# A change to a kernel

A Trainium2 kernel in raw Bass. Each change is traced through the code before it is run; then its result is given, and at the end why.

## The inputs

From the reference program:

~~~python
kernel_name = 'mk_decoder_preln_d2_seqx_r8_2ca469'
~~~

The reference program's inputs, by name, type and shape:

~~~text
x: float32 [8, 256, 256]
ctx_2048: float32 [8, 64, 256]
mask_BxSx4224_bf0: bool [8, 256, 528]
L0_attn_wq: float32 [256, 256]
L0_attn_bq: float32 [256]
L0_attn_wk: float32 [256, 256]
L0_attn_bk: float32 [256]
L0_attn_wv: float32 [256, 256]
L0_attn_bv: float32 [256]
L0_attn_wo: float32 [256, 256]
L0_attn_bo: float32 [256]
L0_xattn_wq: float32 [256, 256]
L0_xattn_wk: float32 [256, 256]
L0_xattn_wv: float32 [256, 256]
L0_xattn_wo: float32 [256, 256]
L0_ffn_router_weight: float32 [8, 256]
L0_ffn_w_in: float32 [8, 1024, 256]
L0_ffn_w_out: float32 [8, 256, 512]
L0_ffn_bias: float32 [256]
L1_attn_Wq: float32 [16, 256, 16]
L1_attn_bq: float32 [16, 16]
L1_attn_Wk: float32 [4, 256, 16]
L1_attn_bk: float32 [4, 16]
L1_attn_Wv: float32 [4, 256, 16]
L1_attn_bv: float32 [4, 16]
L1_xattn_Wq: float32 [256, 256]
L1_xattn_bq: float32 [256]
L1_xattn_Wkv: float32 [256, 512]
L1_xattn_bkv: float32 [512]
L1_xattn_Wp: float32 [256, 256]
L1_xattn_bp: float32 [256]
L1_ffn_w_router: float32 [256, 16]
L1_ffn_we1: float32 [16, 256, 128]
L1_ffn_we3: float32 [16, 256, 128]
L1_ffn_we2: float32 [16, 128, 256]
L1_ffn_ws1: float32 [256, 512]
L1_ffn_ws3: float32 [256, 512]
L1_ffn_ws2: float32 [512, 256]
~~~

## The kernel

This version passes the check below. Parts that the changes do not touch are left out, as marked.

~~~python
from contextlib import ExitStack
import numpy as np
import concourse.bass as bass
from concourse import mybir
F32 = mybir.dt.float32
BF = mybir.dt.bfloat16
I32 = mybir.dt.int32
ALU = mybir.AluOpType
ACT = mybir.ActivationFunctionType
AX = mybir.AxisListType.X
MAGIC = 12582912.0
BIG = 3.0e38
LN255 = float(np.log(255.0))
B, S, D, H, T = 8, 256, 256, 16, 16
class Signals:
# ... lines 16 to 20 left out
    def up(self, kind, *ix, by=1):
        if kind not in self.sem:
            self.sem[kind] = self.ctx.enter_context(self.nc.semaphore("s_" + kind))
        n = self.count.get(kind, 0) + by
        self.count[kind] = n
        if self.building:
            assert self.value[(kind, *ix)] == n, (kind, ix)
        else:
            assert (kind, *ix) not in self.value, (kind, ix)
            self.value[(kind, *ix)] = n
        return self.sem[kind], by
    def landing(self, kind, *ix):
        return self.up(kind, *ix, by=16)
    def at(self, kind, *ix):
        if any(type(i) is int and i < 0 for i in ix):
            return None
        if not self.building:
            return None
        return kind, self.value[(kind, *ix)]
class Queue:
    def __init__(self, e, sig, own):
        self.e, self.sig, self.seen, self.own, self.n = e, sig, {}, own, 0
    def wait_ge(self, *events):
        for ev in events:
            if ev is None:
                continue
            kind, v = ev
            if self.seen.get(kind, 0) < v:
                self.seen[kind] = v
                self.e.wait_ge(self.sig.sem[kind], v)
    def step(self):
        self.n += 1
        return self.sig.up(self.own, self.n)
    def chain(self):
        return self.sig.at(self.own, self.n) if self.n else None
class Tally:
    def same(self, *a, **k):
# ... lines 58 to 64 stand in the diff
    def __init__(self, sig):
        self.sig, self.of = sig, {}
        self.restart()
    def restart(self):
        self.until, self.turn = [[] for _ in range(8)], {}
    def take(self, ring, key, until):
        n = self.turn.get(ring, 0)
        self.turn[ring] = n + 1
        b = ring[n % len(ring)]
        before, self.until[b] = self.until[b], until
        self.of[key] = b
        return b, [self.sig.at(*k) for k in before]
def bc(ap, dim, n):
    shape = list(ap.shape)
    ix = tuple(slice(None) for _ in range(dim)) + (None,)
    return ap[ix].to_broadcast(shape[:dim] + [n] + shape[dim:])
# ... lines 81 to 93 left out
def decoder(nc, I, out):
    with ExitStack() as ctx:
        sig = Signals(nc, ctx)
        up, landing, at = sig.up, sig.landing, sig.at
        banks = Banks(sig)
        def sb(name, shape, dt=F32):
            return ctx.enter_context(nc.sbuf_tensor(name, shape, dt))
        PS = [ctx.enter_context(nc.psum_tensor(f"ps{i}", [128, 512], F32)) for i in range(8)]
        PB = [p[:, :].bitcast(BF) for p in PS]
        x = sb("x", [128, T, D])
        xnT = sb("xnT", [128, 2, T * 128])
        xn = sb("xn", [128, 2, D])
        st = sb("st", [128, T, 6])
        mv = sb("mv", [128, T, 2])
        ve = sb("ve", [128, T])
        rstd = sb("rstd", [128, T])
        half = sb("half", [128, 1])
        upb = sb("upb", [128, 128], BF)
        oneb = sb("oneb", [128, 128], BF)
        slotc = sb("slotc", [128, 1])
# ... lines 114 to 120 stand in the diff
        ctxNw = sb("ctxN", [128, 8 * D])
        ctxV, ctxQ = ctxNw[:, 0:1024].rearrange("p (c d) -> p c d", c=4), halves(ctxNw[:, 1024:2048])
        work = sb("work", [128, 9700])
        SM = sb("SM", [128, 5392])
        RS = 2048 + 128
        NROW = 16 * RS + 128
        XS = nc.dram_tensor("xs_scratch", (NROW, D), F32, kind="Internal").ap()
        YS = nc.dram_tensor("ys_scratch", (79 * 128, D), F32, kind="Internal").ap()
        small = Work(SM, 0, 5136)
        w_att = [halves(small(1536)), halves(W[:, 18464:19232])]
        b_qk = [small(4), W[:, 19232:19235]]
        b_v = [small(256), W[:, 19235:19299]]
# ... lines 133 to 135 left out
        win0, wout0 = halves(W[:, 0:16384]), W[:, 16384:24576]
        we13, we2 = halves(W[:, 0:8192]), W[:, 8192:12288]
        ws13, ws2 = halves(W[:, 12288:14336]), W[:, 14336:15360].rearrange("p (c n) -> p c n", c=4)
        w_r1 = halves(W[:, 15360:15392])
        o = 15392
        wq1, wkv, wp1 = halves(W[:, o:o + 512]), halves(W[:, o + 512:o + 1536]), halves(W[:, o + 1536:o + 2048])
        bq1, bkv, bp1 = W[:, o + 2048:o + 2304], W[:, o + 2304:o + 2816], W[:, o + 2816:o + 3072]
        zt256, sloti = SM[:, 5136:5392], work[:, 9364:9365].bitcast(I32)
        xall = [work[:, 5604:9700].rearrange("p (t n) -> p t n", t=T), W[:, 19616:23712].rearrange("p (t n) -> p t n", t=T)]
        Lg = [work[:, 5476:5604].rearrange("p (t n) -> p t n", t=T), ctxNw[:, 1608:1864].rearrange("p (t n) -> p t n", t=T)]
        kM = SM[:, 0:4096].bitcast(BF).rearrange("p (h n) -> p h n", h=H)
        Vq = ctxNw[:, 1024:1536].bitcast(BF).rearrange("p (c n) -> p c n", c=4)
        sv = ctxNw[:, 1536:1540]
        def rows_of(name):
            return I[name].rearrange("(k p) n -> p k n", p=128)
        def spread(name):
            v = I[name]
            return bass.AP(v.tensor, v.offset, [[0, 128]] + [list(p) for p in v.ap])
        def pair_mms(q, out_, pairs, start=True):
            n = len(pairs)
            for i, (l, r) in enumerate(pairs):
                mm = q.e.matmul(out_, l, r, start=start and i == 0, stop=i == n - 1, skip_group_check=True)
# ... lines 158 to 179 left out
        def ln_norm1(q, s, t, base=()):
# ... lines 181 to 183 left out
            q.wait_ge(at("rstd", s, t), at("ve", s, t), *base)
# ... lines 185 to 189 left out
        def ln_pow(q, s, p):
            for t in (2 * p, 2 * p + 1):
                ln_pow1(q, s, t)
        def ln_norm(q, s, p, base=()):
            for t in (2 * p, 2 * p + 1):
                ln_norm1(q, s, t, base)
# ... lines 196 to 224 left out
        def ends(s):
            if s == 0:
                return []
            if s == 1:
                return [at("x_a0", T - 1), at("f1t", 0, B - 1, 1), at("ps2", 0, B - 1, 3, 2), at("pv", 0, B - 1, 3),
# ... lines 230 to 234 left out
            if s == 4:
                return [at("x_a1", T - 1), at("f1t", 1, B - 1, 1), at("ps2", 1, B - 1, 3, 2), at("pv", 1, B - 1, 3)]
            return [at("x_c1", T - 1), at("c1_s", T - 1, H - 1), at("c1_ot", T - 1), at("c1_o", T - 1)]
        def y_stored(L):
            NT, NY = ((39, 2), (79, 4))[L]
# ... lines 240 to 245 left out
        class Attention:
            def __init__(self, L):
                self.L = L
                wk = Work(work, 0, 9364)
                wb, wc = (Work(W, 12288, 24576), None) if L == 0 else (Work(W, 19616, 24576), Work(W, 4096, 8192))
                self.NK = NK = 16 if L == 0 else 4
                self.per, self.KR = H // NK, 128 if L == 0 else 64
                if L == 0:
                    qk = [wb(2048) for _ in range(6)]
                    self.qw, self.kw = qk[0:3], qk[3:6]
                else:
                    self.qw, self.kw = [wb(2048), wb(2048), wc(2048)], [wb(512), wc(512), wc(512)]
                self.qs = [v.bitcast(BF).rearrange("p (h n) -> p h n", h=H) for v in self.qw]
                self.ks = [v.bitcast(BF).rearrange("p (h n) -> p h n", h=NK) for v in self.kw]
                self.NA = 102 if L == 0 else 96
                self.NB = self.NA + 3
                self.MT = [2, 2 if L == 0 else 1]
                self.MP = [128, 128 if L == 0 else 64]
                self.part = [[wk(128 * m, BF) for _ in range(3)] for m in self.MT]
                self.rf = [aux[:, 512 * w:512 * w + 256 * m] for w, m in enumerate(self.MT)]
                self.V4 = [wk(NK * 64).rearrange("p (j h d) -> p j h d", j=2, d=32) for _ in range(2)]
                self.m = wk(32).rearrange("p (j h) -> p j h", j=2)
                self.mr = wk(32).rearrange("p (j h) -> p j h", j=2)
                self.NPw = wk(128, BF).rearrange("p (j n) -> p j n", j=2)
                self.NP = self.NPw[:, :, 0:48].rearrange("p j (c h) -> p j c h", c=3)
                self.mT = wk(128, BF)
                self.PT = [wk(512) for _ in range(6)]
                self.OT = wk(1024).rearrange("p (g n) -> p g n", g=4)
                self.rc = [wk(16) for _ in range(2)]
                self.On = [wk(256) for _ in range(2)]
                self.OnT = [halves(wk(256)) if L == 0 else None for _ in range(2)]
                self.DQ = nc.dram_tensor(f"q_parts{L}", (2, 3, 128, 512), BF, kind="Internal").ap()
                self.DK = nc.dram_tensor(f"k_parts{L}", (2, 3, self.KR, 512 if L == 0 else 256), BF, kind="Internal").ap()
                self.rp, self.rs, self.r2, self.ro = (0, 1, 6), (2, 3), (4, 5), (7,)
                self.ln = 0 if L == 0 else 3
                self.base = lambda: ends(0 if L == 0 else 3)
# ... lines 282 to 284 left out
            def kinds(self, g, kind):
                return ([4 * g + 2 * kind, 4 * g + 2 * kind + 1], 256, 0) if kind < 2 else ([4 * g + i for i in range(4)], 128, 1)
            def pt(self, b, g, kind):
                return self.PT[(12 * b + 3 * g + kind) % 6]
# ... lines 289 to 291 left out
            def next_ln(self, i):
                return (self.ln, i + 3) if i + 3 < B else (self.ln + 1, i + 2 - B) if B - 2 <= i < B else None
# ... lines 294 to 310 left out
            def pe_scores(self, q, b, u):
                L, qs, ks, NA = self.L, self.qs[b % 3], self.ks[b % 3], self.NA
                j, h0, n, w = self.group(u)
                bk, free = banks.take(self.rs, ("s1", L, b, u), [("mx", L, b, u)])
                q.wait_ge(at("stack", L, b, 5), at("rows", L, 2), at("consts", "all"), *free)
                for i in range(n):
                    h = h0 + i
                    q.e.matmul(PS[bk][:, w * i:w * i + w], qs[0:NA, h, 128 * j:128 * j + 128], ks[0:NA, h // self.per, 0:w],
                               start=i == 0, stop=False, skip_group_check=True)
                ov = PS[bk][:, :].rearrange("p (i n) -> p i n", i=n)
                q.e.matmul(ov[:, :, w - 128:w], idb[:, :], bc(maskQ[:, :], 1, n), start=False, stop=True,
                           skip_group_check=True).then_inc(*up("s1", L, b, u))
            def pe_fold(self, q, b):
                L = self.L
                bk, free = banks.take(self.rp, ("fold", L, b), [("mT", L, b)])
                q.wait_ge(at("NP", L, b), *free)
                for j in range(2):
                    mm = q.e.transpose(PB[bk][:, 128 * j:128 * j + 128], self.NPw[:, j, :], idb[:, :])
                mm.then_inc(*up("fold", L, b))
            def pe_attend_s(self, q, b, g, kind):
                L, qs, ks, NB = self.L, self.qs[b % 3], self.ks[b % 3], self.NB
                bk, free = banks.take(self.r2, ("ps2", L, b, g, kind), [("exp", L, b, g, kind)])
# ... lines 333 to 343 stand in the diff
                    bk, free = banks.take(self.ro, ("pv", L, b, g // 2), [("OT", L, b, g + 1)])
                    q.wait_ge(*free)
# ... lines 346 to 355 stand in the diff
                mm.then_inc(*up("pv", L, b, g))
            def pe_fin1(self, q, b, j):
                L = self.L
                bk, free = banks.take(self.rp, ("f1t", L, b, j), [("On", L, b, j)])
                q.wait_ge(at("OT", L, b, 3), *free)
                for g in range(4):
                    mm = q.e.transpose(PS[bk][:, 128 * g:128 * g + 128], self.OT[:, g, 128 * j:128 * j + 128], idf[:, :])
# ... lines 363 to 373 left out
            def tensor(self, q):
# ... lines 375 to 377 left out
                for i in range(-2, B + 1):
# ... lines 379 to 400 left out
                    for u in range(12):
# ... lines 402 to 411 left out
                        if u == 7 and self.next_ln(i):
                            ln_turn(q, *self.next_ln(i), rp)
# ... lines 414 to 430 left out
            def dve_v(self, q, b):
                L, n = self.L, 16 * self.NK
                q.wait_ge(at("vv", L, b), at("ones", L), at("pv", L, b - 2, 3), *self.w_in())
                ps = PS[banks.of["vv", L, b]][:, 0:2 * n].rearrange("p (j h d) -> p j h d", j=2, d=16)
                q.e.tensor_tensor(self.V4[b % 2][:, :, :, 0:16], ps, bc(heads(b_v[L], 16), 1, 2), ALU.add).then_inc(*up("V", L, b))
            def dve_max(self, q, b, u):
                L = self.L
                j, h0, n, w = self.group(u)
                q.wait_ge(at("s1", L, b, u), *self.base())
                ov = PS[banks.of["s1", L, b, u]][:, :].rearrange("p (i n) -> p i n", i=n)
                q.e.tensor_reduce(self.m[:, j, h0:h0 + n], ov, AX, ALU.max).then_inc(*up("mx", L, b, u))
# ... lines 442 to 451 left out
            def dve_fin1(self, q, b, j):
                L, e = self.L, q.e
                ov = heads(PS[banks.of["f1t", L, b, j]][:, :], 32)
                q.wait_ge(at("f1t", L, b, j), *self.base())
                e.reciprocal(self.rc[j], ov[:, :, 16]).then_inc(*q.step())
                q.wait_ge(q.chain(), at("f2t", b - 1, j) if L == 0 else at("x_a1", 2 * b - 2 + j))
                e.tensor_tensor(heads(self.On[j], 16), ov[:, :, 0:16], bc(self.rc[j], 2, 16), ALU.mult).then_inc(*up("On", L, b, j))
# ... lines 459 to 462 left out
            def vector(self, q):
# ... lines 464 to 470 left out
                q.wait_ge(*self.base())
                e.memset(self.NPw, 0.0).then_inc(*q.step())
                for i in range(-2, B + 1):
# ... lines 474 to 496 left out
                    for u in range(12):
                        if n and u < 8:
                            self.dve_max(q, i + 1, u + 4)
                        if u == 2 and self.next_ln(i):
                            s, p = self.next_ln(i)
# ... lines 502 to 505 left out
                        if u == 5 and self.next_ln(i):
                            ln_norm(q, *self.next_ln(i))
# ... lines 508 to 513 left out
            def act_hi(self, q, b, w):
                L, P = self.L, self.MP[w]
                q.wait_ge(at("qk", L, b, w), at("wr", L, b - 1, 1), *self.w_in(), *self.base())
# ... lines 517 to 526 left out
            def act_mT(self, q, b):
                L = self.L
                q.wait_ge(at("fold", L, b), at("mrow", L, b - 1, 2), *self.base())
                q.e.copy(self.mT[0:48, :], PB[banks.of["fold", L, b]][0:48, 0:256]).then_inc(*up("mT", L, b))
            def act_exp(self, q, b, g, kind):
                L, n = self.L, 4 * b + g - 2
                q.wait_ge(at("ps2", L, b, g, kind), at("pv", L, n // 4, n % 4), *self.base())
                q.e.activation(self.pt(b, g, kind), PS[banks.of["ps2", L, b, g, kind]][:, :], ACT.Exp, scale=0.25).then_inc(
                    *up("exp", L, b, g, kind))
            def act_out(self, q, b, g):
                L = self.L
                q.wait_ge(at("pv", L, b, g), at("f1t", L, b - 1, 1), *self.base())
# ... lines 539 to 543 left out
            def scalar(self, q):
# ... lines 545 to 547 left out
                for i in range(-2, B + 1):
# ... lines 549 to 557 left out
                    for u in range(12):
                        if b:
                            self.act_exp(q, i, u // 3, u % 3)
                        if f and L == 0 and u in (2, 3):
                            self.act_fin2(q, i - 1, u - 2)
                        if b and u == 9:
                            self.act_out(q, i, 1)
                        if u == 8 and self.next_ln(i):
                            ln_copy(q, *self.next_ln(i))
                        self.beside(i, u, kv)
# ... lines 568 to 573 stand in the diff
                    q.wait_ge(at("On", 1, b, j), at("x_e", 0, t, 1), at("xn", 3, t))
                    q.e.tensor_tensor(x[:, t, :], x[:, t, :], self.On[j], ALU.add).then_inc(*up("x_a1", t))
            def pool_fin2(self, q, b, j):
                t = 2 * b + j
                q.wait_ge(*x_ready(0, t), at("w_o0", "b"), at("xn", 0, t))
                q.e.tensor_tensor(x[:, t, :], x[:, t, :], b_o0, ALU.add).then_inc(*up("xa0", t))
            def gpsimd(self, q):
# ... lines 581 to 584 left out
                ln_pow(q, self.ln, 0)
# ... lines 586 to 588 left out
                q.wait_ge(*self.base())
# ... lines 590 to 592 left out
                for i in range(2):
                    for j in range(2):
                        e.memset(self.V4[i][:, j, :, 16:17], 1.0).then_inc(*(up("ones", L) if (i, j) == (1, 1) else q.step()))
                kv = [kv_pool(q)] if L == 1 else []
                for i in range(-2, B + 1):
                    if i >= 1:
                        for j in range(2):
                            (self.pool_fin1 if L == 1 else self.pool_fin2)(q, i - 1, j)
                    if self.next_ln(i):
                        s, p = self.next_ln(i)
# ... lines 603 to 610 stand in the diff
                    if self.L == 0:
                        q.e.dma_start(self.qw[i][96:102, :], I["c_rows"][0:6, :]).then_inc(*landing("rows", 0, 2 * i - 6))
                        q.e.dma_start(self.kw[i][96:105, :], I["c_rows"][6:15, :]).then_inc(*landing("rows", 0, i))
                    else:
                        q.e.dma_start(self.kw[i][96:99, :], I["c_rows"][12:15, 0:512]).then_inc(*landing("rows", 1, i))
            def sp_stack(self, q, b):
                L, r, qs, ks = self.L, b % 2, self.qs[b % 3], self.ks[b % 3]
                DQ, DK = self.DQ[r], self.DK[r]
                q.wait_ge(at("stack", L, b - 2, 5))
                for c, made in enumerate(("hi", "mid", "lo")):
                    q.wait_ge(at(made, L, b, 0), at(made, L, b, 1))
                    q.e.dma_start(DQ[c], self.part[0][c]).then_inc(*landing("wr", L, b, c - 4))
                    q.e.dma_start(DK[c], self.part[1][c][0:self.MP[1], :]).then_inc(*landing("wr", L, b, c - 1))
                def rows(D, c, n):
                    size = D.shape[1] * D.shape[2]
                    return bass.AP(D.tensor, D[c].offset, [[size // 16, 16 * n], [1, size // 16]])
                q.wait_ge(at("wr", L, b, 1), at("stack", L, b - 1, 5), at("ps2", L, b - 3, 3, 2))
                for k, (slot, c) in enumerate(((0, 0), (1, 0), (2, 0), (3, 1), (4, 1), (5, 2))):
                    q.e.dma_start(ks[16 * slot:16 * slot + 16, :, :], rows(DK, c, 1)).then_inc(*landing("stack", L, b, k - 9))
                for k, (slot, n) in enumerate(((0, 3), (3, 2), (5, 1))):
                    q.e.dma_start(qs[16 * slot:16 * slot + 16 * n, :, :], rows(DQ, 0, n)).then_inc(*landing("stack", L, b, 3 + k))
            def sp_max(self, q, b):
                L, qs, NA = self.L, self.qs[b % 3], self.NA
                q.wait_ge(at("mT", L, b))
                for c in range(3):
                    q.e.dma_start(qs[NA + c:NA + c + 1, :, :], self.mT[16 * c:16 * c + 16, :]).then_inc(*landing("mrow", L, b, c))
            def sync(self, q, beside):
                for i in range(-2, B):
                    if i + 2 < B:
                        self.sp_stack(q, i + 2)
                    if beside:
                        for load in beside.pop(0):
                            load()
                    if i + 1 < B:
                        if i + 1 >= 0:
                            self.sp_max(q, i + 1)
        def mix_tensor(q, ring):
            wq, wk, wv, wo = [w_xa[:, :, 256 * i:256 * i + 256] for i in range(4)]
            for _ in range(9):
                yield
            for name, l, r in (("kq", wk, wq), ("vo", wv, wo)):
# ... lines 652 to 656 left out
                for _ in range(4):
                    yield
            for mt in range(2):
# ... lines 660 to 662 left out
                for _ in range(4):
                    yield
            for c in range(2):
# ... lines 666 to 671 left out
                for _ in range(4):
                    yield
        def mix_scalar(q):
            to = {"kq": w_kq, "vo": w_vo, 0: ctxQ[:, 0, :], 1: ctxQ[:, 1, :], 2: ctxV[:, 0:2, :], 3: ctxV[:, 2:4, :]}
            for _ in range(9):
                yield
            for name, dst in to.items():
# ... lines 679 to 681 left out
                for _ in range(4):
                    yield
        class Cross0:
            def __init__(self):
                wk = Work(work, 0, 9700)
                self.KK = [halves(wk(640)) for _ in range(2)]
                self.V = [halves(wk(512)) for _ in range(2)]
                self.Pm = [[wk(384) for _ in range(2)] for _ in range(2)]
# ... lines 690 to 816 left out
            def gpsimd(self, q):
                self.pool_front(q, 0)
                for b in range(B):
                    if b:
                        ln_pow(q, 2, b - 1)
                    if b + 2 < B:
                        ln_pow(q, 1, b + 2)
# ... lines 824 to 828 left out
        class Experts:
            def __init__(self, L):
                self.L = L
                self.NE, self.K, self.NT, self.NC = (8, 2, 39, 4) if L == 0 else (16, 4, 79, 1)
                NE, K, NT = self.NE, self.K, self.NT
                self.HD = HD = 128 * self.NC
# ... lines 835 to 840 left out
                self.selb = wr(T * NE // 2, BF).rearrange("p (t e) -> p t e", e=NE)
                self.cb = wr((T + 1) * NE // 2, BF).rearrange("p (t e) -> p t e", e=NE)
# ... lines 843 to 851 left out
                self.ce, self.cf, self.endt, self.shift = [wk(NE) for _ in range(4)]
                self.col, self.offrow = wk(2), wk(256)[0:1, :].bitcast(I32)
                self.tails = wk(NE)[0:1, :].bitcast(I32)
                self.offs, self.rows = self.offrow[:, 0:128], self.offrow[:, 128:256]
                self.XB = [wk(256) for _ in range(self.NX)]
                self.XT = [halves(wk(256)) for _ in range(2)]
# ... lines 858 to 862 left out
                self.Ub = [wk(HD) for _ in range(2)]
                self.UT = [wk(HD) for _ in range(2)]
                self.YB = [wk(256) for _ in range(self.NY)]
                if L == 1:
                    self.sU = [wk(512) for _ in range(4)]
                    self.sS = [wk(512) for _ in range(2)]
# ... lines 869 to 874 left out
                self.base = lambda: ends(2 if L == 0 else 5)
                self.w_in = lambda: [at("w_m0", "d")] if L == 0 else [at("w_m1", "1")]
            def pe_slots(self, q):
                L, NT, NC, HD = self.L, self.NT, self.NC, self.HD
                regs = {}
                for i in range(NT + 3):
# ... lines 881 to 887 left out
                    if 1 <= i <= NT:
# ... lines 889 to 898 left out
                        for c in range(n):
                            for k in range(2):
                                mm = q.e.matmul(PS[bks[c]][:, 0:N], self.XT[s % 2][:, k, :],
                                                w[:, k, bass.ds(regs[s] + 512 * c if c else regs[s], N)],
                                                start=k == 0, stop=k == 1, skip_group_check=True)
                        mm.then_inc(*up("up", L, s))
                    if 2 <= i <= NT + 1:
# ... lines 906 to 908 left out
                        for c in range(NC):
                            mm = q.e.transpose(PS[bk][:, 128 * c:128 * c + 128], self.Ub[s % 2][:, 128 * c:128 * c + 128], idf[:, :])
                        mm.then_inc(*up("u_t", L, s))
                    if i >= 3:
# ... lines 913 to 916 left out
                        for c in range(NC):
                            mm = q.e.matmul(PS[bk][:, 0:256], self.UT[s % 2][:, 128 * c:128 * c + 128],
                                            w[:, bass.ds(regs[s] + 256 * c if c else regs[s], 256)],
                                            start=c == 0, stop=c == NC - 1, skip_group_check=True)
# ... lines 921 to 923 left out
            def pe_rank(self, q, p, ring):
# ... lines 925 to 927 left out
                q.e.matmul(PS[b][:, 0:2 * NE], upb[:, :], self.selb[:, 2 * p:2 * p + 2, :].rearrange("p t e -> p (t e)"),
                           start=True, stop=False, skip_group_check=True)
                q.e.matmul(PS[b][:, 0:2 * NE], oneb[:, :], self.cb[:, 2 * p:2 * p + 2, :].rearrange("p t e -> p (t e)"),
                           start=False, stop=True, skip_group_check=True).then_inc(*up("rank", L, p))
# ... lines 932 to 997 left out
            def dve_rank_b(self, q, p):
# ... lines 999 to 1001 left out
                e.tensor_tensor(Ia[:, ts, :], PS[banks.of["rank", L, p]][:, 0:2 * self.NE].rearrange("p (t e) -> p t e", t=2),
                                bc(self.base1, 1, 2), ALU.add).then_inc(*up("rank_d", L, p))
# ... lines 1004 to 1013 left out
            def dve_route(self, q):
# ... lines 1015 to 1020 left out
                ln_norm(q, self.ln, B - 1, self.base())
# ... lines 1022 to 1024 left out
                q.wait_ge(at("tot", L), *self.base())
# ... lines 1026 to 1052 left out
            def dve_gates(self, q):
# ... lines 1054 to 1068 left out
                e.scalar_tensor_tensor(out=G, in0=G, scalar=1.0 if L == 0 else 0.8, in1=bc(self.s1[:, 1, :], 2, NE),
# ... lines 1070 to 1082 left out
                e.tensor_tensor(Ib, Ia, bc(self.shift, 1, T), ALU.add).then_inc(*q.step())
# ... lines 1084 to 1094 left out
            def dve_slots(self, q):
                L, NT, HD = self.L, self.NT, self.HD
                gates = [self.dve_gates(q)]
                for i in range(1, NT + 3):
# ... lines 1099 to 1104 left out
                    if 2 <= i <= NT + 1:
                        s = i - 2
                        q.wait_ge(at("u_t", L, s), at("down", L, s - 2), *self.base())
# ... lines 1108 to 1110 left out
            def y_copy(self, q, s, by, copy):
                L, i = self.L, s % self.NY
                if self.y_by(s) == by:
                    q.wait_ge(at("down", L, s), at(f"st{i}", L, s - self.NY), *self.base())
                    copy(self.YB[i], PS[banks.of["down", L, s]][:, 0:256]).then_inc(*up(by, L, s))
            def dve_shared(self, q, blk):
                for c in range(4):
                    q.wait_ge(at("sh_s", blk, c), at("sh_b", blk, c), at("sh_o", 4 * blk - 1), *self.base())
# ... lines 1119 to 1147 left out
            def scalar(self, q):
                L, NT, HD = self.L, self.NT, self.HD
# ... lines 1150 to 1153 left out
                for i in range(NT + 3):
# ... lines 1155 to 1157 left out
                    if i < NT:
                        s = i
                        q.wait_ge(at("x_t", L, s), at("up", L, s - 2), *self.base())
                        q.e.copy(self.XT[s % 2], halves(PS[banks.of["x_t", L, s]][:, 0:256])).then_inc(*up("xT", L, s))
                    if 1 <= i <= NT:
                        s = i - 1
                        q.wait_ge(at("up", L, s), at("u_t", L, s - 2), *self.base())
# ... lines 1165 to 1170 left out
            def act_shared(self, q, blk):
                for c in range(4):
                    q.wait_ge(at("sh_a", blk, c), at("sh_m", blk, c - 2) if c > 1 else at("sh_m", blk - 1, c + 2), *self.base())
                    q.e.activation(self.sS[c % 2], PS[banks.of["sh_a", blk, c]][:, :], ACT.Silu).then_inc(*up("sh_s", blk, c))
                    yield
            def pool_scatter(self, q, p):
                L, K = self.L, self.K
                for t in (2 * p, 2 * p + 1):
                    for j in range(K):
                        q.wait_ge(at("idx", L, p), at("xn", self.ln, t))
                        q.e.indirect_dma_start(XS, bass.IndirectOffsetOnAxis(ap=self.idx[:, t, j:j + 1], axis=0),
                                               xall[L][:, t, :], None).then_inc(*landing("sc", L, t, j))
                        yield
            def gpsimd(self, q):
                L, K = self.L, self.K
                ln_pow(q, self.ln, B - 1)
                steps([self.pool_scatter(q, B - 1)], 99)
                if L == 0:
                    q.wait_ge(*self.base())
# ... lines 1190 to 1196 left out
            def fetch(self, q, t):
# ... lines 1198 to 1200 left out
                for j in range(K):
                    q.e.indirect_dma_start(self.YG[(K * t + j) % len(self.YG)], None, YS[0:128 * self.NT, :],
                                           bass.IndirectOffsetOnAxis(ap=self.idy[:, t, j:j + 1], axis=0)).then_inc(*landing(f"g{t % 4}", L, t, j))
            def sync(self, q):
                L, NT, NX, NY = self.L, self.NT, self.NX, self.NY
                def load(s):
                    q.wait_ge(at("sc", L, T - 1, self.K - 1), at("zt", L, self.NE - 1), at("offs", L))
                    row = q.e.value_load(self.rows[0:1, s:s + 1], min_val=0, max_val=self.row_max)
                    q.wait_ge(at("x_t", L, s - NX), *self.base())
                    q.e.dma_start(self.XB[s % NX], XS[bass.ds(row, 128), :]).then_inc(*landing(f"ld{s % NX}", L, s))
                q.wait_ge(at("tails", L), at("zt", 0, 7) if L else at("dummy", 1))
                for i in range(self.NE):
                    row = q.e.value_load(self.tails[0:1, i:i + 1], min_val=0, max_val=self.NE * RS - 128)
                    q.e.dma_start(XS[bass.ds(row, 128), :], zt256).then_inc(*landing("zt", L, i))
                for i in range(NX - 1):
                    load(i)
                for i in range(NT + 3):
                    if i + NX - 1 < NT:
                        load(i + NX - 1)
                    if i >= 3:
                        s = i - 3
                        q.wait_ge(at(self.y_by(s), L, s))
                        q.e.dma_start(YS[128 * s:128 * s + 128, :], self.YB[s % NY]).then_inc(*landing(f"st{s % NY}", L, s))
        kvw = Work(W, 0, 12288)
        kv_f, kv_am, kv_s, kv_r = kvw(512), kvw(16), kvw(16), kvw(16)
        K3 = kvw(512, BF).rearrange("p (h c) -> p h c", c=64)
        vT, vq = halves(kvw(1024)), halves(kvw(512, BF))
        def kv_base():
            return ends(3)
        def kv_tensor(q, ring):
            for c in range(4):
# ... lines 1232 to 1240 left out
                for _ in range(12):
# ... lines 1242 to 1244 left out
                for g in range(8):
                    mm = q.e.transpose(PB[bk][:, 128 * g:128 * g + 128], K3[:, 2 * g:2 * g + 2, :].rearrange("p h c -> p (h c)"), idb[:, :])
                mm.then_inc(*up("kv_k", c))
                yield
            for _ in range(6):
# ... lines 1250 to 1252 left out
            for c in range(4):
                for m in range(2):
                    mm = q.e.transpose(PB[bk][:, 256 * c + 128 * m:256 * c + 128 * m + 128], vq[:, m, 128 * c:128 * c + 128], idb[:, :])
            mm.then_inc(*up("kv_q"))
        def kv_vector(q):
# ... lines 1258 to 1260 left out
            for c in range(4):
# ... lines 1262 to 1273 left out
                for _ in range(9):
# ... lines 1275 to 1302 left out
        def kv_pool(q):
# ... lines 1304 to 1306 left out
            for c in range(4):
                for _ in range(5):
                    yield
                q.wait_ge(at("kv_r", c))
                e.tensor_tensor(k3, k3, bc(kv_r, 2, 16), ALU.mult).then_inc(*q.step())
# ... lines 1312 to 1319 left out
                e.tensor_tensor(k3, k3, bc(kv_s, 2, 16), ALU.mult).then_inc(*q.step())
# ... lines 1321 to 1334 left out
        def kv_scalar(q):
            for c in range(4):
# ... lines 1337 to 1339 left out
                for _ in range(13):
                    yield
        class Cross1:
            def __init__(self):
                wk = Work(work, 0, 8460)
                self.am, self.qf = wk(16), wk(256)
                self.Q3 = wk(512, BF).rearrange("p (h c) -> p h c", c=64)
                self.q3T = [wk(512, BF).rearrange("p (g n) -> p g n", g=8) for _ in range(2)]
                self.sq, self.nsq = [wk(16) for _ in range(2)], [wk(16) for _ in range(2)]
                self.rq, self.s4, self.mm, self.nb = wk(16), wk(16), wk(16), wk(16)
                self.se, self.rs = [wk(16) for _ in range(2)], wk(16)
                self.ee = [wk(1024) for _ in range(3)]
                self.ei = [wk(512, BF) for _ in range(2)]
                self.aT = [wk(512, BF) for _ in range(3)]
                self.On, self.OnT = wk(256), halves(wk(256))
                self.r1, self.r2, self.r3, self.bO = (0, 1), (2, 3, 4, 5), (6,), (7,)
                self.N = H * T
                self.rounds = [divmod(i, H) for i in range(H * (T + 3))]
            def unit(self, n):
                return divmod(n, H) if n >= 0 else (-1, -1)
# ... lines 1360 to 1369 left out
            def pe_qt(self, q, t):
                bk, free = banks.take(self.r1, ("c1_qt", t), [("c1_q3", t)])
                q.wait_ge(at("c1_Q3", t), *free)
                for g in range(8):
                    mm = q.e.transpose(PB[bk][:, 128 * g:128 * g + 128], self.Q3[:, 2 * g:2 * g + 2, :].rearrange("p h c -> p (h c)"), idb[:, :])
# ... lines 1375 to 1379 left out
            def pe_turn(self, q, n):
                bk, free = banks.take(self.r3, ("c1_at", n), [("c1_aT", n)])
                q.wait_ge(at("c1_ei", n), *free)
                for c in range(8):
                    mm = q.e.transpose(PB[bk][:, 128 * c:128 * c + 128], self.ei[n % 2][:, 128 * c:128 * c + 128], idb[:, :])
                mm.then_inc(*up("c1_at", n))
            def pe_pv(self, q, t, hp):
                n = 8 * t + hp
                if hp == 0:
                    _, free = banks.take(self.bO, ("c1_pv", t), [("c1_On", t)])
                    q.wait_ge(*free)
                q.wait_ge(at("c1_aT", n), at("kv_Vq"))
                for h in (2 * hp, 2 * hp + 1):
                    for c in range(4):
                        mm = q.e.matmul(PS[7][:, 16 * h:16 * h + 16], self.aT[n % 3][:, 512 * (h % 2) + 128 * c:512 * (h % 2) + 128 * c + 128],
                                        Vq[:, c, 16 * h:16 * h + 16], start=h == 0 and c == 0, stop=c == 3, skip_group_check=True)
# ... lines 1396 to 1436 left out
            def dve_queries(self, q, t):
# ... lines 1438 to 1448 left out
                q.wait_ge(q.chain(), at("c1_exp", t - 2, H - 1))
                e.tensor_scalar(self.sq[t % 2], s4, 0.25, None, ALU.mult).then_inc(*q.step())
# ... lines 1451 to 1454 left out
                e.tensor_tensor(q3, q3, bc(rq, 2, 16), ALU.mult).then_inc(*q.step())
# ... lines 1456 to 1464 left out
            def dve_on(self, q, t):
                q.wait_ge(at("c1_rs", t), at("c1_pv", 8 * t + 7), at("c1_ot", t - 1))
                q.e.tensor_tensor(heads(self.On, 16), heads(PS[7][:, 0:256], 16), bc(self.rs, 2, 16), ALU.mult).then_inc(*up("c1_On", t))
            def vector(self, q):
# ... lines 1469 to 1477 left out
                for i, (t, h) in enumerate(self.rounds):
# ... lines 1479 to 1488 left out
                    if h == 8 and 1 <= t < T + 1:
                        q.wait_ge(at("c1_exp", t - 1, H - 1))
# ... lines 1491 to 1509 left out
            def act_q3T(self, q, t):
                q.wait_ge(at("c1_qt", t), at("c1_s", t - 2, H - 1), *ends(4))
                q.e.copy(self.q3T[t % 2], PB[banks.of["c1_qt", t]].rearrange("p (g n) -> p g n", g=8)).then_inc(*up("c1_q3", t))
            def act_exp(self, q, t, h):
                n = H * t + h
                q.wait_ge(at("c1_nb", t, h), at("c1_ei", n // 2 - 3), at("c1_rs", t - 2))
                q.e.activation(self.ee[n // 2 % 3][:, 512 * (h % 2):512 * (h % 2) + 512], PS[banks.of["c1_s", t, h]][:, :], ACT.Exp, bias=self.nb[:, h:h + 1],
                               scale=self.sq[t % 2][:, h:h + 1], accum_out=self.se[t % 2][:, h:h + 1]).then_inc(*up("c1_exp", t, h))
# ... lines 1518 to 1535 left out
            def pool_Q3(self, q, t):
                q.wait_ge(at("c1_qr", t), at("c1_z"), at("c1_qt", t - 1))
                q.e.tensor_scalar(self.Q3[:, :, 0:48].rearrange("p h (c d) -> p h c d", d=16), bc(heads(self.qf, 16), 2, 3), 127.0, -127.0,
# ... lines 1539 to 1570 left out
            attention[1].tensor(q)
            cross1.tensor(q)
            experts[1].tensor(q)
        def vector_program(q):
            e = q.e
            e.memset(half[:, :], -0.5).then_inc(*up("consts", "half"))
            q.wait_ge(at("c", "sq"))
# ... lines 1578 to 1585 stand in the diff
            e.tensor_copy(slotc[:, :], sloti).then_inc(*up("consts", "all"))
            attention[0].vector(q)
            cross0.vector(q)
            experts[0].vector(q)
            attention[1].vector(q)
            cross1.vector(q)
            experts[1].vector(q)
# ... lines 1593 to 1599 left out
        def gpsimd_program(q):
            q.e.iota(sloti, pattern=[[0, 1]], base=0, channel_multiplier=1).then_inc(*up("iota"))
            attention[0].gpsimd(q)
            cross0.gpsimd(q)
            experts[0].gpsimd(q)
            attention[1].gpsimd(q)
            cross1.gpsimd(q)
            experts[1].gpsimd(q)
        def sync_program(q):
            e = q.e
            xd, od = I["x"].rearrange("(t p) d -> p t d", p=128), out.rearrange("(t p) d -> p t d", p=128)
# ... lines 1611 to 1617 stand in the diff
            attention[0].sp_rows(q)
            e.dma_start(x[:, 2:8, :], xd[:, 2:8, :]).then_inc(*landing("x1", 0))
            q.wait_ge(at("consts", "all"))
            win_d, c0 = rows_of("w_in0"), 2048
            win = [late(win0[:, k, c:c + c0], win_d[:, k, c:c + c0], "w_m0", k, c) for k, n in ((0, 8192), (1, 4096)) for c in range(0, n, c0)]
            attention[0].sync(q, [
                [late(x[:, 8:16, :], xd[:, 8:16, :], "x2", 0)],
# ... lines 1625 to 1631 left out
            e.dma_start(win0[:, 1, 4096:8192], win_d[:, 1, 4096:8192]).then_inc(*landing("w_m0", "c"))
            e.dma_start(wout0.rearrange("p (c n) -> p c n", c=32), I["w_out0"].rearrange("(c p) n -> p c n", p=128)).then_inc(*landing("w_m0", "d"))
            experts[0].sync(q)
            q.wait_ge(at("down", 0, 38))
            e.dma_start(w_att[1], rows_of("w_att1")).then_inc(*landing("w_at1", "w"))
            e.dma_start(b_qk[1], I["b_qk1"]).then_inc(*landing("w_at1", "qk"))
            e.dma_start(b_v[1], spread("b_v1")).then_inc(*landing("w_at1", "b"))
            attention[1].sp_rows(q)
            e.dma_start(wq1, rows_of("w_q1")).then_inc(*landing("w_cr1", "q"))
            e.dma_start(wkv, rows_of("w_kv1")).then_inc(*landing("w_cr1", "kv"))
            e.dma_start(wp1, rows_of("w_p1")).then_inc(*landing("w_cr1", "p"))
            e.dma_start(bq1, spread("b_q1")).then_inc(*landing("w_cr1", "bq"))
            e.dma_start(bkv, spread("b_kv1")).then_inc(*landing("w_cr1", "bkv"))
            e.dma_start(bp1, spread("b_p1")).then_inc(*landing("w_cr1", "bp"))
            attention[1].sync(q, [[], [],
                [late(ws13, rows_of("ws13"), "w_m1", "s")],
                [late(ws2, I["ws2"].rearrange("(c p) n -> p c n", p=128), "w_m1", "t")],
                [late(w_r1, rows_of("w_r1"), "w_m1r", "r")],
                [late(we2.rearrange("p (c n) -> p c n", c=16), I["we2"].rearrange("(c p) n -> p c n", p=128), "w_m1", "2")]])
            q.wait_ge(*ends(4), at("kv_Vq"), at("kv_q"), at("kv_kM", 3, 1))
            e.dma_start(we13, rows_of("we13")).then_inc(*landing("w_m1", "1"))
            experts[1].sync(q)
            for t in range(T):
                q.wait_ge(at("x_e", 1, t, 3))
                e.dma_start(od[:, t, :], x[:, t, :]).then_inc(*landing("out", t))
# ... lines 1657 to 1662 left out
        ln_before.clear()
        with nc.Block() as block:
            block.tensor(lambda e: tensor_program(Queue(e, sig, "pe")))
            block.vector(lambda e: vector_program(Queue(e, sig, "dve")))
            block.scalar(lambda e: scalar_program(Queue(e, sig, "act")))
            block.gpsimd(lambda e: gpsimd_program(Queue(e, sig, "pool")))
# ... lines 1669 to 1679 stand in the diff
            b = r.view(np.uint32)
            b = ((b + 0x7FFF + ((b >> 16) & 1)) & 0xFFFF0000).astype(np.uint32).view(np.float32)
            out.append(b)
            r = (r - b).astype(np.float32)
        return out
    start = 2.0 ** (-8.0 / H)
    slopes = np.array([start * start ** h for h in range(H)], np.float32) * np.float32(4)
    pos = np.arange(S, dtype=np.float32)
    rows = np.ones((15, H, S), np.float32)
    rows[3:6] = pos
    for c in range(3):
        rows[6 + c] = part(slopes[:, None] * pos[None, :])[c]
        rows[9 + c] = -part(slopes)[c][:, None]
    bits = (rows.reshape(15, H * S // 2, 2).view(np.uint32) >> 16).astype(np.uint32)
    return {"c_sq": sq, "c_rows": (bits[:, :, 0] | (bits[:, :, 1] << 16)).view(np.float32)}
_OUT = ((2048, 256), "float32")
def layout(inp):
    c = np.ascontiguousarray
    cat = np.concatenate
    a = {k: np.asarray(v) for k, v in inp.items()}
    m = {"x": c(a["x"].reshape(2048, 256))}
    order = np.arange(256).reshape(8, 2, 16).transpose(1, 2, 0).reshape(256)
    order1 = np.arange(64).reshape(4, 16).T.reshape(64)
    m["w_att0"] = cat([a["L0_attn_wq"][:, order], a["L0_attn_wk"][:, order], a["L0_attn_wv"]], 1)
    m["b_qk0"] = c(cat([a["L0_attn_bq"][order], a["L0_attn_bk"][order]]).reshape(4, 128).T)
# ... lines 1705 to 1708 left out
    m["ctxT"] = c(ctx.reshape(512, 256).T)
    m["w_in0"] = c(a["L0_ffn_w_in"].transpose(2, 0, 1).reshape(256, 8192))
    m["w_out0"] = c(a["L0_ffn_w_out"].transpose(0, 2, 1).reshape(4096, 256))
    m["w_r0"] = c(a["L0_ffn_router_weight"].T)
    m["b_m0"] = a["L0_ffn_bias"]
    flat = lambda w: w.transpose(1, 0, 2).reshape(256, -1)
    m["w_att1"] = cat([flat(a["L1_attn_Wq"])[:, order], flat(a["L1_attn_Wk"])[:, order1], flat(a["L1_attn_Wv"])], 1)
    m["b_qk1"] = c(cat([a["L1_attn_bq"].reshape(-1)[order], a["L1_attn_bk"].reshape(-1)[order1], np.zeros(64, np.float32)]).reshape(3, 128).T)
    m["b_v1"] = a["L1_attn_bv"].reshape(-1)
# ... lines 1718 to 1720 left out
    m["we2"] = a["L1_ffn_we2"].reshape(2048, 256)
# ... lines 1722 to 1726 left out
def kernel(**inputs):
# ... lines 1728 to 1731 left out
    I = {k: nc.dram_tensor(f"in_{k}", v.shape, mybir.dt.from_np(v.dtype), kind="ExternalInput").ap()
         for k, v in arrays.items()}
    out = nc.dram_tensor("out_0", _OUT[0], F32, kind="ExternalOutput").ap()
    decoder(nc, I, out)
    r = _run(nc, [{f"in_{k}": v for k, v in arrays.items()}], core_ids=[0])
    return r.results[0]["out_0"].reshape(8, 256, 256)
~~~

## The check

Each version is built for the chip and then run in the instruction-level simulator with its race detector on. The run must end, and the outputs must be finite and agree with the reference within bounds. A version can fail by a data race, a semaphore race, a deadlock, NaN or inf, wrong values, a read of memory that it has not written, or a refusal by the build. The simulator fills memory that was never written with NaN and refuses most reads of bytes that still belong to an earlier tile. The race detector takes semaphore waits and drains, with what follows from them, as order. Queue order serves between TensorE's matmuls and transposes, except in the row-tile case below; on another engine it does not order a compute instruction's write after an earlier compute instruction's read, whatever the distance. It also counts as data races, when nothing orders them, two engines on one PSUM bank and 32-partition quadrant, reads included; two matmuls from different row tiles of one tiling mode into one bank and quadrant; and two Pool instructions in which different Q7 cores both read or both write the same 16 partitions, the cores being counted from each operand's start partition. A wait on an engine's compute instruction covers its earlier compute instructions. Most reads of SBUF or PSUM bytes last written under another tensor's name are refused, padding included.

## Change 1, to the kernel above

~~~diff
--- before.py
+++ after.py
@@ -58,7 +58,7 @@
         return self
     matmul = transpose = tensor_copy = tensor_tensor = tensor_scalar = tensor_reduce = reciprocal = same
     scalar_tensor_tensor = bn_stats = bn_aggr = memset = max = match_replace = copy = activation = same
-    iota = dma_start = indirect_dma_start = then_inc = wait_ge = same
+    iota = affine_select = dma_start = indirect_dma_start = then_inc = wait_ge = same
     def value_load(self, *a, **k):
         return 0
 class Banks:
@@ -114,7 +114,6 @@
         idf = sb("idf", [128, 128])
         idb = sb("idb", [128, 128], BF)
         maskQ = sb("maskQ", [128, 128], BF)
-        maskK = sb("maskK", [128, 128], BF)
         aux = sb("aux", [128, 1024])
         W = sb("W", [128, 24576])
         ctxT = sb("ctxT", [128, 2, 512])
@@ -333,11 +332,9 @@
                 hs, w, kt = self.kinds(g, kind)
                 q.wait_ge(at("mrow", L, b, 2), *free)
                 for i, h in enumerate(hs):
-                    q.e.matmul(PS[bk][:, w * i:w * i + w], ks[0:NB, h // self.per, 128 * kt:128 * kt + 128], qs[0:NB, h, 256 - w:256],
-                               start=i == 0, stop=False, skip_group_check=True)
-                ov = PS[bk][:, :].rearrange("p (i n) -> p i n", i=len(hs))
-                q.e.matmul(ov[:, :, 0:128], idb[:, :], bc(maskK[:, :], 1, len(hs)), start=False, stop=True,
-                           skip_group_check=True).then_inc(*up("ps2", L, b, g, kind))
+                    mm = q.e.matmul(PS[bk][:, w * i:w * i + w], ks[0:NB, h // self.per, 128 * kt:128 * kt + 128], qs[0:NB, h, 256 - w:256],
+                                    start=i == 0, stop=i == len(hs) - 1, skip_group_check=True)
+                mm.then_inc(*up("ps2", L, b, g, kind))
             def pe_attend_v(self, q, b, g):
                 L, V = self.L, self.V4[b % 2]
                 if g % 2 == 0:
@@ -346,10 +343,10 @@
                 bo, o0 = banks.of["pv", L, b, g // 2], 256 * (g % 2)
                 q.wait_ge(at("V", L, b))
                 for i in range(4):
-                    q.wait_ge(at("exp", L, b, g, i // 2))
+                    q.wait_ge(at("keep", L, b, g, i // 2))
                     q.e.matmul(PS[bo][32 * i:32 * i + 32, o0:o0 + 256], V[:, 0, (4 * g + i) // self.per, :],
                                self.pt(b, g, i // 2)[:, 256 * (i % 2):256 * (i % 2) + 256], start=True, stop=False, skip_group_check=True)
-                q.wait_ge(at("exp", L, b, g, 2))
+                q.wait_ge(at("keep", L, b, g, 2))
                 for i in range(4):
                     mm = q.e.matmul(PS[bo][32 * i:32 * i + 32, o0 + 128:o0 + 256], V[:, 1, (4 * g + i) // self.per, :],
                                     self.pt(b, g, 2)[:, 128 * i:128 * i + 128], start=False, stop=True, skip_group_check=True)
@@ -568,6 +565,12 @@
                     if n:
                         self.act_mT(q, i + 1)
                 steps(kv, 999)
+            def pool_keep(self, q, b, g, kind):
+                hs, w, _ = self.kinds(g, kind)
+                v = self.pt(b, g, kind).rearrange("p (i n) -> p i n", n=w)[:, :, 0:128]
+                q.wait_ge(at("exp", self.L, b, g, kind))
+                q.e.affine_select(out=v, in_=v, pattern=[[0, len(hs)], [1, 128]], compare_op=ALU.is_ge, fill=0.0, base=0,
+                                  channel_multiplier=-1).then_inc(*up("keep", self.L, b, g, kind))
             def pool_fin1(self, q, b, j):
                 if self.L == 1:
                     t = 2 * b + j
@@ -603,8 +606,11 @@
                         if s == 3 and p + 1 < B:
                             experts[0].fetch(q, 2 * p + 2)
                             experts[0].fetch(q, 2 * p + 3)
-                        ln_pow(q, s, p)
                     for u in range(12):
+                        if u == 3 and self.next_ln(i):
+                            ln_pow(q, *self.next_ln(i))
+                        if 0 <= i < B:
+                            self.pool_keep(q, i, u // 3, u % 3)
                         self.beside(i, u, kv)
             def sp_rows(self, q):
                 for i in range(3):
@@ -1578,8 +1584,7 @@
             e.tensor_copy(idf[:, :], W[:, 0:128]).then_inc(*q.step())
             e.tensor_copy(idb[:, :], W[:, 0:128]).then_inc(*q.step())
             e.tensor_copy(maskQ[:, :], W[:, 128:256]).then_inc(*q.step())
-            e.tensor_copy(maskK[:, :], W[:, 256:384]).then_inc(*q.step())
-            e.tensor_copy(upb[:, :], W[:, 384:512]).then_inc(*q.step())
+            e.tensor_copy(upb[:, :], W[:, 256:384]).then_inc(*q.step())
             e.memset(oneb[:, :], 1.0).then_inc(*q.step())
             e.memset(zt256, 0.0).then_inc(*up("consts", "z256"))
             q.wait_ge(at("iota"))
@@ -1611,7 +1616,7 @@
             def late(dst, src, *name):
                 return lambda: e.dma_start(dst, src).then_inc(*landing(*name))
             e.dma_start(x[:, 0:2, :], xd[:, 0:2, :]).then_inc(*landing("x", 0))
-            e.dma_start(W[:, 0:512], I["c_sq"]).then_inc(*landing("c", "sq"))
+            e.dma_start(W[:, 0:384], I["c_sq"]).then_inc(*landing("c", "sq"))
             e.dma_start(w_att[0], rows_of("w_att0")).then_inc(*landing("w_att", 0))
             e.dma_start(b_qk[0], I["b_qk0"]).then_inc(*landing("w_att", "qk"))
             e.dma_start(b_v[0], spread("b_v0")).then_inc(*landing("w_att", "b"))
@@ -1669,11 +1674,10 @@
             block.sync(lambda e: sync_program(Queue(e, sig, "sp")))
 def constants():
     i = np.arange(128)
-    sq = np.zeros((128, 512), np.float32)
-    sq[:, 384:512] = np.where(i[:, None] < i[None, :], 1.0, 0.0)
+    sq = np.zeros((128, 384), np.float32)
+    sq[:, 256:384] = np.where(i[:, None] < i[None, :], 1.0, 0.0)
     sq[:, 0:128] = np.eye(128)
     sq[:, 128:256] = np.where(i[None, :] > i[:, None], -1e30, 0.0)
-    sq[:, 256:384] = np.where(i[:, None] > i[None, :], -1e30, 0.0)
     def part(v):
         out, r = [], v.astype(np.float32)
         for _ in range(3):
~~~

### Trace

1. Hunks in order.
- `Tally` gains `affine_select` as a stub.
- The SBUF tensor `maskK` is removed.
- `pe_attend_s` drops the identity × `maskK` matmul. The last score matmul of the loop now has `stop` and the `ps2` increment.
- `pe_attend_v` waits on `keep` instead of `exp`.
- New `pool_keep`: an `affine_select` in place on `self.pt(b, g, kind)`, semaphore kind `keep`.
- Pool loop: `ln_pow` moves from before the `u` loop to `u == 3`, and `pool_keep` runs at each `u` for `0 <= i < B`.
- The `c_sq` image shrinks from 512 to 384 columns, `upb` moves to 256:384, and the DMA becomes `W[:, 0:384]`.

2. Stub. The dry pass calls `q.e.affine_select(...).then_inc(...)`. `Tally.same` is now bound to that name and returns `self`, so `up("keep", ...)` records its values. There are 12 per batch, 96 per layer, in the order b, g, kind. The build pass runs the same loop, so `assert self.value[...] == n` holds.

3. Constants. `sq` is (128, 384): the identity in 0:128, the `maskQ` source in 128:256, the strict upper triangle in 256:384. The copies read 0:128, 128:256 and 256:384, and the DMA brings 384 columns into 384. Printed code reads none of columns 384:512 as constants. No printed line names `maskK` after the change except the removed ones. This closes on shapes.

4. PSUM group in `pe_attend_s`. For kind 0, `hs` has two heads and w = 256; the columns are 0:256 and 256:512. `start=i == 0` clears the bank's written bits, and the second head's matmul finds its columns clear and overwrites. For kind 2 there are four columns of 128 and the same rule applies. Each region gets one matmul, so nothing has to accumulate. The removed matmul carried the `ps2` increment; the last loop matmul now carries it, and matmuls complete in program order as the Trainium skill's TensorE page states. `act_exp` therefore reads a finished bank.

5. Mask geometry. The partition is key p and the free index is the query n. `pattern=[[0, len(hs)], [1, 128]]`, `base=0`, `channel_multiplier=-1` gives n − p, kept when ≥ 0. The removed mask was −1e30 for `i[:, None] > i[None, :]`, key above query, the same set. For kinds 0 and 1, keys 0..127 meet queries 0..255, and the view `[:, :, 0:128]` of w = 256 takes queries 0..127; queries 128..255 need no mask. For kind 2, keys 128..255 meet queries 128..255, and the view is the whole tile. The shapes are [128, 2, 128] and [128, 4, 128], matching the pattern. The operand is SBUF fp32 (`wk(512)`), so Pool is not asked to reach PSUM.

6. Does PE read a tile before Pool ends? `pe_attend_v` waits `at("keep", L, b, g, i // 2)` and then kind 2. `pool_keep` waits `exp` of the same key first. Columns 128:256, which only ACT wrote, are covered through that chain: exp → Pool's wait → keep → PE's wait.

7. Does ACT overwrite a tile Pool still holds? The ring is `(12b + 3g + kind) % 6`, two groups deep. At b=0 g=2, `act_exp` waits `at("pv", L, 0, 0)`; that PV waited for the keeps of group 0. For b=7 g=3 it waits pv of 7,1, likewise. Closed by the `n = 4 * b + g - 2` wait. Neighbouring `pool_keep` instructions touch separate slots and all start at partition 0, so each core meets only its own partitions.

8. Deadlock. At i=0, Pool does keeps u=0,1,2 (group 0), then `ln_pow` at u=3, then group 1. `ln_pow` depends on DVE statistics issued at DVE's u=2, preceded by `dve_max` for units up to 6 of batch 1. Those need PE scores; how PE interleaves `pe_scores` and `pe_attend_v` is left out. Group 0's keeps come before the `ln_pow` wait, so PE can pass attend group 0. For i=−2 no keep is issued; at i=7 `next_ln` still yields the next phase. DVE's `ln_norm` is at u=5 and PE's `ln_turn` at u=7, after Pool's u=3. No cycle appears in the printed lines.

9. Value reaching the exponential. Formerly masked cells were −1e30 before `ACT.Exp` and gave 0. Now Exp sees the raw future score less the row maximum. How large can it be in layer 0? The extra rows are `c_rows[0:6]` on the query side (ones ×3, pos ×3) and `c_rows[6:15]` on the key side (slope·pos parts, −slope parts, ones). The sum is slope·(key − query), which is positive for future keys. The row maximum in `mT` comes from `pe_scores`, which still uses `maskQ`, so it covers causal keys only.

10. Numbers. `start = 2.0 ** (-8.0 / H)` with H=16 is 0.70711; head 0's slope is 0.70711·4, and `scale=0.25` restores 0.70711 per position. For query 0 the only causal key is 0, so m = s(0,0). For key 127 the argument is 0.70711·127 = 89.80 plus the content difference s(0,127) − s(0,0). The fp32 limit is exp(88.72). Overflow needs a content difference above −1.08. Key 126 gives 89.10 (difference above −0.37), key 125 gives 88.39 (above +0.33), and query 1 with key 127 gives about 89.1. Queries 128 with key 255 in kind 2 also have distance 127, though there m ranges over many keys. Head 1, slope 0.5, stops at 63.5 and is safe. So only head 0, but over eight batches and several cells, content differences near zero are enough. The input scale is left out; all eight batches staying below is unlikely.

11. Does the overflow reach an output? `affine_select` chooses 0.0 rather than multiplying, so an inf cell is replaced before PV reads it, and outputs would be finite. The inf is nevertheless written to `PT` by the `activation` in group 0, kind 0 of batch 0, and read by the Pool instruction. Inf on the way is a failure kind of the check. Layer 1 has only the ones rows `c_rows[12:15]`, no position bias, so it stays moderate.

12. Weighing. Ordering, shapes, mask direction and the constant image close. The remaining fault is the unmasked exponential in layer 0, head 0, whose argument reaches about 89.8 against 88.7. The forecast is a non-finite value written by the exponential early in layer 0. The uncertainty lies in whether a later-discarded inf is noticed, and in the unseen size of the content scores.

Verdict before the run: it produces NaN or inf (chance of passing: 27 in 100).

### Result

The version produced NaN or inf.

~~~text
NonfiniteError: dt.float32@ps4_set:[[512, 128], [1, 512]]_acted has 4 nonfinite elements, 0.006103515625%
~~~

## Trying a fix

Steps 9 and 10 found this fault. Bank `ps4` is the first of `self.r2`, and 4 of its 128 × 512 activation results are non-finite, matching a few corner cells of head 0. The exponent must stay below 88.72 before `affine_select` discards those cells.

~~~diff
--- before.py
+++ after.py
@@ -109,4 +109,5 @@
         rstd = sb("rstd", [128, T])
         half = sb("half", [128, 1])
+        lowc = sb("lowc", [128, 1])
         upb = sb("upb", [128, 128], BF)
         oneb = sb("oneb", [128, 128], BF)
@@ -528,6 +529,6 @@
             def act_exp(self, q, b, g, kind):
                 L, n = self.L, 4 * b + g - 2
-                q.wait_ge(at("ps2", L, b, g, kind), at("pv", L, n // 4, n % 4), *self.base())
-                q.e.activation(self.pt(b, g, kind), PS[banks.of["ps2", L, b, g, kind]][:, :], ACT.Exp, scale=0.25).then_inc(
+                q.wait_ge(at("ps2", L, b, g, kind), at("pv", L, n // 4, n % 4), at("consts", "all"), *self.base())
+                q.e.activation(self.pt(b, g, kind), PS[banks.of["ps2", L, b, g, kind]][:, :], ACT.Exp, bias=lowc[:, 0:1], scale=0.25).then_inc(
                     *up("exp", L, b, g, kind))
             def act_out(self, q, b, g):
@@ -1581,4 +1582,5 @@
             e = q.e
             e.memset(half[:, :], -0.5).then_inc(*up("consts", "half"))
+            e.memset(lowc[:, :], -16.0).then_inc(*q.step())
             q.wait_ge(at("c", "sq"))
             e.tensor_copy(idf[:, :], W[:, 0:128]).then_inc(*q.step())
~~~

The bias of -16 lowers 89.80 to 73.80, so a content difference must exceed 14.9 to overflow. Every weight and the ones column of `V4` share the factor exp(-16), so the division in `dve_fin1` cancels it. `lowc` takes less space than the removed `maskK`, and the wait on `consts` orders its memset. The remaining risks are slightly coarser rounding of the exponent and a race or stall around `pool_keep` that the overflow hid. Chance of passing: 80 in 100.

The patched version passed the check.

The run confirms that nothing overflows with these inputs and that `pool_keep`'s order holds; no chip ran it. The patch cures the fault by a margin, not a bound: a content difference above 14.9 would still overflow. The message names no head, so head 0 is inferred. The ones column of `V4` itself stays 1.0; it is the sum of weights that it yields that carries the factor exp(-16), as the weighted sums do, and so the division cancels it. The added `at("consts", "all")` is more order than needed, since `pe_scores` already waits for it. A minimum on the scores before `ACT.Exp` would bound every input.

## Why change 1 failed

An exponential that runs before the causal mask must stay finite on future cells too, and subtracting a maximum taken over causal cells does not bound them. Before the change the matmul with `maskK` added −1e30 to those cells, so `ACT.Exp` gave 0.

The rule on nonfinite values is the check's. On a chip the select may discard the inf before PV; that was not run.

The trace in hindsight. The forecast was right, and by the real cause; steps 9 and 10 decided it, and their recounted values hold.

Step 10 rested on the left-out input scale ("unlikely"), and step 8 on left-out PE lines; the patched version ran to its end, which settles step 8 for this build. Step 11's placing in "group 0, kind 0 of batch 0" was a guess: the bank fits it, but kind 2 of that group and other tiles use the same bank.

The result settles step 12's doubts: the inf is noticed although a select follows it, and the content scores were large enough.

To carry over. When a causal mask moves from before an exponential to after it, bound the largest unmasked argument, position bias included, against the fp32 exp limit, using the maximum that is actually subtracted.
